# A change to a kernel

A Trainium2 kernel in raw Bass. Each change is traced through the code before it is run; then its result is given, and at the end why.

## The inputs

The reference program's inputs, by name, type and shape:

~~~text
L0_attn_x: float32 [2, 1024, 128]
L0_attn_Wq: float32 [128, 128]
L0_attn_Wk: float32 [128, 128]
L0_attn_Wv: float32 [128, 128]
L0_attn_Wbeta: float32 [128, 32]
L0_attn_bbeta: float32 [32]
L0_attn_Wo: float32 [128, 128]
L0_attn_bo: float32 [128]
L0_attn_ln_gamma: float32 [128]
L0_attn_ln_beta: float32 [128]
L0_ffn_router_w: float32 [8, 128]
L0_ffn_w1: float32 [8, 128, 512]
L0_ffn_w2: float32 [8, 512, 128]
L0_c: float32 [2, 128]
L0_wmod: float32 [128, 768]
~~~

## The kernel

This version passes the check below. Parts that the changes do not touch are left out, as marked.

~~~python
import numpy as np
import concourse.bass as bass
from concourse import mybir
from contextlib import ExitStack
F32 = mybir.dt.float32
BF16 = mybir.dt.bfloat16
U32 = mybir.dt.uint32
ALU = mybir.AluOpType
ACT = mybir.ActivationFunctionType
AX = mybir.AxisListType
P = 128
B, S, DM = 2, 1024, 128
H, DH, C = 16, 8, 2
HC = H * C
ROPE_HALF = DH // 2
NE, FF = 8, 512
TOPK = 2
NTOK = B * S
PAIRS = NTOK * TOPK
CAP = int(1.25 * PAIRS / NE) + 1
LN_EPS = 1e-5
DEN_EPS = 1e-6
LOGIT_MAX = float(np.log(0.999 / 0.001))
TG = 4
GPB = S // (TG * P)
GROUPS = B * GPB
BLK = 32
BPT = P // BLK
SUB = 8
NSUB = BLK // SUB
HG = 4
NHG = H // HG
E1 = DH + 1
HALF = H // 2
SW = HALF * E1
HP = BLK // (C * DH)
PW = HP * E1
NB = TG * BPT
GT = TG * P
RW = DM + 2
CM = CAP - 1
CT = CM // P
ARENA = 21248
ROWS = 12 * 512
FA = (CT + 1) // 2
CH = 1 + FA * P
NHALF = [(0, CH), (CH, CAP - CH)]
FT = FF // P
UPS = [(f, n) for n in range(2) for f in range(FT)]
UPS_A = FT + 1
def last_at(e):
    return CT - 2 if e < NE - 1 else FA - 1
# ... lines 53 to 60 left out
NCONST = _at
WALL = 3 * DM + HC
ROWV = 3 * DM + HC
def constants():
# ... lines 65 to 89 left out
    tab = lambda f: np.tile(f(ang).astype(np.float32).reshape(S // P, P, ROPE_HALF).transpose(1, 0, 2).reshape(P, -1), (1, B))
# ... lines 91 to 94 left out
    g, at = np.divmod(np.arange(GROUPS * TG * TOPK), TG * TOPK)
# ... lines 96 to 99 left out
OUT_ORDER = list(range(GROUPS))
POOL_OUT = OUT_ORDER[1::4]
VECTOR_OUT = [g for g in OUT_ORDER if g not in POOL_OUT]
class Event:
    def __init__(self, sem, per, ahead):
        self.sem, self.per, self.ahead = sem, per, per if ahead else 0
    def now(self, step, k=None):
        return step * self.per + (self.ahead + (self.per if k is None else k))
    def before(self, step, k=None):
        assert self.ahead
        return step * self.per + (self.per if k is None else k)
class Part:
    def __init__(self, g, step, lo, hi, banks):
        self.g, self.step, self.lo, self.hi = g, step, lo, hi
        self.n = hi - lo
        self.tiles = range(lo, hi)
        self.T_y, self.T_o, self.T_n, self.T_l, self.T_h = banks
        self.stats = 2 * (2 * lo + 1) if lo else 0
def program(nc, x_d, wall_d, wo_d, rows_d, rwt_d, w1_d, w2_d, ct_d, wmod_d, const_d, bo_d, out_d):
    x_v = x_d.rearrange("b (g t p) c -> (b g) p t c", t=TG, p=P)
    out_v = out_d.rearrange("b (g t p) c -> (b g) p t c", t=TG, p=P)
    disp_d = nc.dram_tensor("dispatched", [ROWS, RW], F32, kind="Internal").ap()
    pair_d = nc.dram_tensor("pair_out", [PAIRS + NTOK, DM], F32, kind="Internal").ap()
    pair_v = pair_d[0:PAIRS, :].rearrange("(g p n) c -> g p (n c)", g=GROUPS, p=P)
    token_v = pair_d[PAIRS:PAIRS + NTOK, :].rearrange("(g p n) c -> g p (n c)", g=GROUPS, p=P)
    def w1_v(e):
        return w1_d[bass.ds(e, 1), :, :].rearrange("e p f -> p (e f)")
    def w2_v(e):
        return w2_d[bass.ds(e, 1), :, :].rearrange("e (f p) h -> p (e f) h", p=P)
    ctx = ExitStack()
    with ctx:
        def sb(name, shape, dt=F32):
            return ctx.enter_context(nc.sbuf_tensor(name, shape, dt))
        def sem(name):
            return ctx.enter_context(nc.semaphore(name))
# ... lines 135 to 141 left out
        K = {n: const[:, s] for n, s in COL.items()}
# ... lines 143 to 181 left out
        X = sb("X", [P, GROUPS, TG * DM])
# ... lines 183 to 272 left out
        last_id = sb("last_id", [NE, 1])
        last_b = sb("last_b", [NE, 1])
        last_idx = sb("last_idx", [NE, 2], U32)
        ps = ctx.enter_context(nc.psum_tensor("ps", [P, 8, 512], F32))
        S_ps = ps[:, 0:NHG, 0:P]
        D_ps = ps[:, 0:NHG, P:2 * P]
        T4 = ps[:, 4, :]
        T5 = ps[:, 5, :]
        T6 = ps[:, 6, :]
        T7 = ps[:, 7, :]
        O_ps = ps[:, 6, 0:H * E1]
        Z_ps = ps[:, 4, 0:TG * HC]
        T7_top = ps[:, 7, 256:512]
# ... lines 286 to 349 left out
        w_done = event("weights_done", TG, "dve")
# ... lines 351 to 366 left out
        row_done = event("h2_rows", 2, "act")
        s_gated_h, s_resid = sem("gated_h2"), sem("input_with_gated_h2")
        lg_ps = event("logits_ps", 1)
        lg_done = event("logits_done", 1)
# ... lines 371 to 375 left out
        slot_steps = event("slot_steps", 6, "dve")
# ... lines 377 to 401 left out
        s_ys, s_yo = sem("pairs_combined"), sem("out_ready")
        s_pys, s_pyo = sem("pool_pairs_combined"), sem("pool_out_ready")
        s_out = sem("out_written")
        def made(n, a):
            return 2 * (n - 1) + a + 1
        def whole(g):
            return Part(g, g, 0, TG, (T6, T7, T4, T7_top, T4))
        half_a = Part(GROUPS - 1, GROUPS - 1, 0, TG - 1, (T4, T5, T4, T4, T5))
        half_b = Part(GROUPS - 1, GROUPS, TG - 1, TG, (T6, T7, T6, T6, T7))
        def rope_table(name, g, lo, hi):
            v = K[name].rearrange("p (g t d) -> p g t d", g=GROUPS, t=TG)[:, g, lo:hi, :]
            return v.unsqueeze(2).to_broadcast([P, hi - lo, 2 * H, ROPE_HALF])
        def proj_bank(g, t):
            return ps[:, 5 - t % 2 if g else 4 + t % 2, :]
        def row_bank(u, a):
            return ps[:, 6 + (u * CT + a) % 2, :]
        def rows_made(e, a):
            return a + 1 + (a > last_at(e))
# ... lines 420 to 424 left out
        def apart(eng):
            eng.sem_inc(s_apart, 1)
# ... lines 427 to 516 left out
            def rows_of(v, g):
                return v[:, bass.ds(g, 1), :].rearrange("p g (t c) -> p (g t) c", c=DM)
# ... lines 519 to 588 left out
        def _(act):
# ... lines 590 to 592 left out
            def input_inv_std(n, lo, hi):
                act.wait_ge(stats_a.sem, stats_a.now(hi - 2))
                a_.activation(log_ve[:, lo:hi], ve[:, lo:hi], ACT.Ln).then_inc(s_log, 1)
                act.wait_ge(s_log, n)
                a_.activation(rstd[:, lo:hi], log_ve[:, lo:hi], ACT.Exp, scale=-0.5).then_inc(s_rstd, 1)
            def inv_std(p, n):
                at = slice(p.lo, p.hi)
                act.wait_ge(stats_b.sem, stats_b.now(p.g, p.stats + (n + 1) * (2 * p.n + 1)))
                a_.activation(log_ve[:, 0, at], ve[:, 0, at], ACT.Ln).then_inc(log_done.sem, 1)
                act.wait_ge(log_done.sem, log_done.now(p.step, n + 1))
                a_.activation(rstd[:, 0, at], log_ve[:, 0, at], ACT.Exp, scale=-0.5).then_inc(rstd_done.sem, 1)
# ... lines 604 to 606 left out
            def rows_of(v, g):
                return v[:, bass.ds(g, 1), :].rearrange("p g (t c) -> p (g t) c", c=DM)
            def normalised(g):
                act.wait_ge(s_shift, min(g + 1, 3))
                at = bass.ds(g + 1, 1)
                for t in range(TG):
                    a_.activation(n1[:, t, :], rows_of(X, g)[:, t, :], ACT.Identity, bias=shift[:, at, t],
                                  scale=rstd[:, at, t]).then_inc(n1_done.sem, 1)
            def layer_input(g):
                act.wait_ge(n1T.sem, n1T.now(g))
                act.wait_ge(s_modc_sb, 3)
                if g:
                    act.wait_ge(keep_done.sem, keep_done.now(g - 1))
                a_.activation(hT[:], T5 if g else T4, ACT.Identity, bias=modc[:, 0, bass.ds(g, 1)], scale=modc[:, 1, bass.ds(g, 1)]).then_inc(hT_done.sem, 1)
            def projections(g):
                for t in range(TG):
                    act.wait_ge(proj.sem, proj.now(g, t + 1))
                    a_.copy(raw[:, t, :], proj_bank(g, t)[:, 0:3 * DM]).then_inc(raw_done.sem, 1)
            def softplus(g):
                act.wait_ge(zclamp.sem, zclamp.now(g))
                a_.activation(ze[:], zl[:], ACT.Exp, scale=-1.0).then_inc(zexp.sem, 1)
                act.wait_ge(zexp.sem, zexp.now(g))
                a_.activation(rate[:], ze[:], ACT.Ln, bias=1.0).then_inc(rate_done.sem, 1)
            def query_factors(g):
                act.wait_ge(expo_ps.sem, expo_ps.now(g))
                for i in range(NSUB):
                    f = a_.activation(fq[:, :, i], T4[:, 0:TG * HC], ACT.Exp, bias=K["qbias"][:, i:i + 1], scale=-1.0)
                f.then_inc(fq_done.sem, 1)
            def key_factors(g):
                act.wait_ge(expo_ps.sem, expo_ps.now(g))
                for i in range(NSUB):
                    f = a_.activation(fk[:].rearrange("p t h i -> p (t h) i")[:, :, i], T5[:, i * TG * HC:(i + 1) * TG * HC],
                                      ACT.Exp, bias=K["kbias"][:, i:i + 1])
                f.then_inc(fk_done.sem, 1)
            def block_factors(g):
                act.wait_ge(expo_ps.sem, expo_ps.now(g))
                a_.activation(ex[:, TG * HC:3 * TG * HC], T4[:, TG * HC:3 * TG * HC], ACT.Exp, scale=-1.0).then_inc(ex_done.sem, 1)
                if g >= 2:
                    act.wait_ge(st_done.sem, st_done.now(g - 2))
                a_.activation(dec[:, g % 2], T4[:, 3 * TG * HC:3 * TG * HC + TG * 2 * BPT], ACT.Exp, scale=-1.0).then_inc(dec_done.sem, 1)
            def feature_exp(g):
                act.wait_ge(rot_done.sem, rot_done.now(g))
                a_.activation(rexp[:], rot[:], ACT.Exp, bias=one_neg[:]).then_inc(rexp_done.sem, 1)
            def query_factors_T(g):
                act.wait_ge(tfq.sem, tfq.now(g))
                for j in range(HG):
                    f = a_.mul(fqx[:, :, :, j, :].rearrange("p t b s -> p (t b) s"),
                               T5.rearrange("p (n s) -> p n s", s=BLK), K["hmask"][:, j:j + 1])
                f.then_inc(fqx_done.sem, 1)
            def keys_T(g, bank=T4):
                act.wait_ge(tk.sem, tk.now(g))
                a_.copy(kT[:], bank).then_inc(kT_done.sem, 1)
            def values(g):
                act.wait_ge(s_dms, 1)
                act.wait_ge(raw_done.sem, raw_done.now(g))
                if g >= 2:
                    act.wait_ge(att_ps.sem, att_ps.now(g - 2))
                a_.copy(v1[:, g % 2, :, :, 0:DH], raw[:, :, 2 * DM:3 * DM].rearrange("p t (h d) -> p t h d", d=DH)).then_inc(v1_done.sem, 1)
            def block_values(g, lo=0, hi=BPT):
                act.wait_ge(v1_done.sem, v1_done.now(g))
                for j in range(lo, hi):
                    a_.mul(vx[:, g % 2, :, j, :], v1[:, g % 2].rearrange("p t h e -> p t (h e)"), K["blk"][:, j:j + 1]).then_inc(vx_done.sem, 1)
            def queries_T(g):
                for a, bank in enumerate((T4, T5)):
                    act.wait_ge(tqi.sem, tqi.now(g, a + 1))
                    a_.copy(qiT[:, a, :], bank).then_inc(qiT_done.sem, 1)
            def copy_scores(g, t):
                act.wait_ge(scored.sem, scored.now(g, t + 1))
                if t >= 2:
                    act.wait_ge(w_done.sem, w_done.now(g, t - 1))
                else:
                    act.wait_ge(w_done.sem, w_done.before(g, TG - 1 + t))
                a_.copy(s_sb[:, t % 2], S_ps).then_inc(s_copied.sem, 1)
            def output_T(p):
                act.wait_ge(yT_ps.sem, yT_ps.now(p.step))
                a_.copy(yT[:, p.lo * P:p.hi * P], p.T_y[:, p.lo * P:p.hi * P]).then_inc(yT_done.sem, 1)
            def second_input(p):
                act.wait_ge(n2T.sem, n2T.now(p.step))
                at = bass.ds(p.g, 1)
                a_.activation(h2T[:, p.lo * P:p.hi * P], p.T_n[:, p.lo * P:p.hi * P], ACT.Identity, bias=modc[:, 2, at], scale=modc[:, 3, at]).then_inc(h2T_done.sem, 1)
            def pair_rows(p):
                act.wait_ge(h2_ps.sem, h2_ps.now(p.step))
                for k in range(TOPK):
                    a_.copy(row[:, p.g, p.lo:p.hi, k, 0:DM], p.T_h.rearrange("p (t c) -> p t c", c=DM)[:, p.lo:p.hi]).then_inc(row_done.sem, 1)
            def gap(p):
                act.wait_ge(dl_done.sem, dl_done.now(p.step))
                a_.activation(de[:, p.lo:p.hi], dl[:, p.lo:p.hi], ACT.Exp).then_inc(de_done.sem, 1)
# ... lines 694 to 696 left out
                    act.wait_ge(s_bo, 16)
                a_.activation(h_keep[:], hT[:], ACT.Identity, bias=bo_col[:], scale=1.0).then_inc(keep_done.sem, 1)
            def act_body(g, more):
                n = g + 1
                m = g + 2
                if more:
                    projections(n)
                    values(n)
                    block_values(n, 0, 2)
                    feature_exp(n)
                    query_factors(n)
                    block_factors(n)
                copy_scores(g, 2)
                if more:
                    key_factors(n)
                copy_scores(g, 3)
                if more:
                    query_factors_T(n)
                    keys_T(n)
                    block_values(n, 2, BPT)
                    if m < GROUPS:
                        normalised(m)
                    output_T(whole(g))
                    queries_T(n)
                    act.wait_ge(o_ps.sem, o_ps.now(g))
                    kept_input(n)
                    inv_std(whole(g), 0)
                    copy_scores(n, 0)
                    if m < GROUPS:
                        layer_input(m)
                    copy_scores(n, 1)
                    inv_std(whole(g), 1)
                    if m < GROUPS:
                        softplus(m)
                    second_input(whole(g))
                    pair_rows(whole(g))
                    gap(whole(g))
                else:
                    output_T(half_a)
                    inv_std(half_a, 0)
                    inv_std(half_a, 1)
                    second_input(half_a)
                    output_T(half_b)
                    pair_rows(half_a)
                    gap(half_a)
                    inv_std(half_b, 0)
                    inv_std(half_b, 1)
                    second_input(half_b)
                    pair_rows(half_b)
                    gap(half_b)
            normalised(0)
            act.wait_ge(s_ms, 4)
            layer_input(0)
            softplus(0)
            projections(0)
            act.wait_ge(s_const, 16)
            values(0)
            block_values(0, 0, 1)
            feature_exp(0)
            query_factors(0)
            key_factors(0)
# ... lines 758 to 765 left out
            normalised(1)
            act.wait_ge(s_bo, 16)
            kept_input(0)
            layer_input(1)
            input_inv_std(3, 3, GROUPS + 1)
            softplus(1)
            for g in range(GROUPS - 1):
                act_body(g, True)
            act_body(GROUPS - 1, False)
            act.preload_act_table(ACT.Silu)
            for i in range(NE // 2):
                for u in range(2):
                    for k, (f, n) in enumerate(UPS):
                        c0, cn = NHALF[n]
                        act.wait_ge(up_ps[u].sem, up_ps[u].now(i, k + 1))
                        if k == 0:
                            act.wait_ge(r_ps[u].sem, r_ps[u].before(i))
                            act.wait_ge(last_done[u].sem, last_done[u].before(i))
                        a_.activation(hid[:, u, f, c0:c0 + cn], ps[:, k % 4, 0:cn], ACT.Silu).then_inc(hid_done[u].sem, 1)
        @block.vector
        def _(dve):
# ... lines 787 to 809 left out
            def rows_of(v, g):
                return v[:, bass.ds(g, 1), :].rearrange("p g (t c) -> p (g t) c", c=DM)
# ... lines 812 to 821 left out
            def rope_products(g, lo=0, hi=TG):
                dve.wait_ge(raw_done.sem, raw_done.now(g, hi))
                uv = raw[:, lo:hi, 0:2 * DM].rearrange("p t (h r d) -> p t h r d", r=2, d=ROPE_HALF)
                for n, (m_, r, name) in enumerate(((m1, 0, "cos"), (m2, 1, "sin"), (m3, 0, "sin"), (m4, 1, "cos"))):
                    v_.tensor_tensor(m_[:, lo:hi], uv[:, :, :, r, :], rope_table(name, g, lo, hi), ALU.mult).then_inc(rope_a.sem, hi - lo)
                    if n == 3 and hi == TG:
                        block_rates(g)
# ... lines 829 to 832 left out
            def rotated(g):
                dve.wait_ge(rope_a.sem, rope_a.now(g))
                flat = lambda m: m[:].rearrange("p t h d -> p (t h) d")
                rv = rot[:].rearrange("p t h (r d) -> p (t h) r d", d=ROPE_HALF)
                v_.scalar_tensor_tensor(rv[:, :, 0, :], flat(m1), 1.0, flat(m2), ALU.add, ALU.subtract).then_inc(rot_done.sem, 1)
                v_.scalar_tensor_tensor(rv[:, :, 1, :], flat(m3), 1.0, flat(m4), ALU.add, ALU.add).then_inc(rot_done.sem, 1)
            def features(g):
                dve.wait_ge(rexp_done.sem, rexp_done.now(g))
                v_.scalar_tensor_tensor(phi[:].rearrange("p t h d -> p (t h d)"), rexp[:].rearrange("p t h d -> p (t h d)"), 1.0,
                                        rot[:].rearrange("p t h d -> p (t h d)"), ALU.min, ALU.max).then_inc(phi_done.sem, 1)
            def decayed_queries(g):
                dve.wait_ge(phi_done.sem, phi_done.now(g))
                dve.wait_ge(ex_done.sem, ex_done.now(g))
                for t in range(TG):
                    f = ex[:, (TG + t) * HC:(TG + t + 1) * HC].rearrange("p (h c) -> p h c", c=C)
                    v_.tensor_tensor(qi[:, t], phi[:, t, 0:H, :].unsqueeze(2).to_broadcast([P, H, C, DH]),
                                     f.unsqueeze(3).to_broadcast([P, H, C, DH]), ALU.mult).then_inc(qi_done.sem, 1)
            def queries_T(g):
                dve.wait_ge(tq.sem, tq.now(g))
                for j in range(HG):
                    f = v_.tensor_scalar(qx[:, :, :, j, :].rearrange("p t b s -> p (t b) s"),
                                         T4.rearrange("p (n s) -> p n s", s=BLK), K["hmask"][:, j:j + 1], None, ALU.mult)
                f.then_inc(qx_done.sem, 1)
            def factors_T(g, bank=T5):
                dve.wait_ge(tfk.sem, tfk.now(g))
                v_.tensor_copy(fkT[:], bank).then_inc(fkT_done.sem, 1)
            def states(g, t, first=False):
                dve.wait_ge(u_ps.sem, u_ps.now(g, t + 1))
                for j in range(BPT):
                    n = BPT * t + j
                    for a in range(2):
                        if n:
                            dve.wait_ge(st_done.sem, st_done.now(g, made(n, a)))
                        elif first:
                            dve.wait_ge(s_state0, 1)
                            dve.wait_ge(dec_done.sem, dec_done.now(g))
                        else:
                            dve.wait_ge(carry_done.sem, carry_done.now(g - 1))
                            dve.wait_ge(dec_done.sem, dec_done.now(g))
                        if n == NB - 1 and a == 0:
                            dve.wait_ge(sbd_done.sem, sbd_done.now(g, 1))
                        at = (2 * t + a) * BPT + j
                        v_.scalar_tensor_tensor(state[:, (n + 1) % NB, a, :], state[:, n, a, :], dec[:, g % 2, at:at + 1],
                                                U_ps[:, a, j, :], ALU.mult, ALU.add).then_inc(st_done.sem, 1)
            def mask_states(g, t):
                dve.wait_ge(st_done.sem, st_done.now(g, made(BPT * t + BPT - 1, 1)))
                if t >= 2:
                    dve.wait_ge(att_ps.sem, att_ps.now(g, t - 1))
                else:
                    dve.wait_ge(att_ps.sem, att_ps.before(g, TG - 1 + t))
                pairs = [P, BPT * 2, SW // PW, PW]
                v_.tensor_tensor(sbd[:, t % 2].rearrange("p j a (h w) -> p (j a) h w", w=PW),
                                 state[:, BPT * t:BPT * (t + 1)].rearrange("p j a w -> p (j a) w").unsqueeze(2).to_broadcast(pairs),
                                 K["smask"].rearrange("p (h w) -> p h w", w=PW).unsqueeze(1).to_broadcast(pairs), ALU.mult).then_inc(sbd_done.sem, 1)
            def gated(g, t):
                dve.wait_ge(s_copied.sem, s_copied.now(g, t + 1))
                if t >= 2:
                    dve.wait_ge(att_ps.sem, att_ps.now(g, t - 1))
                else:
                    dve.wait_ge(att_ps.sem, att_ps.before(g, TG - 1 + t))
                v_.scalar_tensor_tensor(wts[:, t % 2].rearrange("p (a h) t -> p a (h t)", a=NHG), s_sb[:, t % 2], 0.0,
                                        D_ps, ALU.max, ALU.mult).then_inc(w_done.sem, 1)
            def normed(g, t):
                dve.wait_ge(att_ps.sem, att_ps.now(g, t + 1))
                ov_ = O_ps.rearrange("p (h e) -> p h e", e=E1)
                v_.tensor_scalar(den[:, t, :], ov_[:, :, DH], DEN_EPS, None, ALU.add).then_inc(den_done.sem, 1)
                dve.wait_ge(den_done.sem, den_done.now(g, t + 1))
                v_.reciprocal(rden[:, t, :], den[:, t, :]).then_inc(rden_done.sem, 1)
                dve.wait_ge(rden_done.sem, rden_done.now(g, t + 1))
                v_.tensor_tensor(y[:, t], ov_[:, :, 0:DH], rden[:, t, :].unsqueeze(2).to_broadcast([P, H, DH]), ALU.mult).then_inc(y_done.sem, 1)
            def own_norm(p):
                dve.wait_ge(o_ps.sem, o_ps.now(p.step))
                layernorm(p.T_o.rearrange("p (t c) -> p t c", c=DM), 0, stats_b.sem, stats_b.now(p.g, p.stats), p.lo, p.hi)
                ag = attn_g[:].rearrange("p b g c -> p (b g) c")[:, bass.ds(p.g, 1), :].rearrange("p a c -> p (a c)")
                for t in p.tiles:
                    v_.scalar_tensor_tensor(z3[:, t, :], p.T_o[:, t * P:(t + 1) * P], mv[:, 0, t, 0:1], ag, ALU.subtract, ALU.mult).then_inc(z3_done.sem, 1)
                dve.wait_ge(rstd_done.sem, rstd_done.now(p.step, 1))
                dve.wait_ge(xb_done.sem, xb_done.now(p.g))
                for t in p.tiles:
                    dve.wait_ge(z3_done.sem, z3_done.now(p.g, t + 1))
                    x_ = rows_of(X, p.g)[:, t, :]
                    v_.scalar_tensor_tensor(x_, z3[:, t, :], rstd[:, 0, t:t + 1], x_, ALU.mult, ALU.add).then_inc(x2_done.sem, 1)
            def second_statistics(p):
                layernorm(rows_of(X, p.g), 0, stats_b.sem, stats_b.now(p.g, p.stats + 2 * p.n + 1), p.lo, p.hi,
                          ready=lambda t: (x2_done.sem, x2_done.now(p.g, t + 1)))
            def second_norm(p):
                dve.wait_ge(rstd_done.sem, rstd_done.now(p.step, 2))
                for t in p.tiles:
                    v_.tensor_scalar(n2[:, t, :], rows_of(X, p.g)[:, t, :], mv[:, 0, t, 0:1], rstd[:, 0, t:t + 1], ALU.subtract, ALU.mult).then_inc(n2_done.sem, 1)
            def choice(p):
                at = slice(p.lo, p.hi)
                dve.wait_ge(lg_ps.sem, lg_ps.now(p.step))
                v_.tensor_copy(lg[:, at], p.T_l[:, 0:TG * NE].rearrange("p (t e) -> p t e", e=NE)[:, at]).then_inc(lg_done.sem, 1)
                dve.wait_ge(lg_done.sem, lg_done.now(p.step))
                apart(dve)
                for t in p.tiles:
                    v_.max(mx[:, t, :], lg[:, t, :]).then_inc(mx_done.sem, 1)
                for t in p.tiles:
                    dve.wait_ge(mx_done.sem, mx_done.now(p.g, t + 1))
                    apart(dve)
                    v_.max_index(ix[:, t, :], mx[:, t, :], lg[:, t, :]).then_inc(ix_done.sem, 1)
                v_.tensor_tensor(dl[:, at], mx[:, at, 1], mx[:, at, 0], ALU.subtract).then_inc(dl_done.sem, 1)
                dve.wait_ge(ix_done.sem, ix_done.now(p.g, p.hi))
                v_.tensor_copy(ef[:, at], ix[:, at, 0:TOPK]).then_inc(choice_steps.sem, 1)
                dve.wait_ge(choice_steps.sem, choice_steps.now(p.step, 1))
                v_.tensor_tensor(oh[:, at], K["iota"].unsqueeze(1).unsqueeze(1).to_broadcast([P, p.n, TOPK, NE]),
                                 ef[:, at].unsqueeze(3).to_broadcast([P, p.n, TOPK, NE]), ALU.is_equal).then_inc(choice_steps.sem, 1)
                dve.wait_ge(choice_steps.sem, choice_steps.now(p.step, 2))
                v_.tensor_tensor(msk[:, at], oh[:, at, 0, :], oh[:, at, 1, :], ALU.add).then_inc(choice_steps.sem, 1)
            def counted(p):
                dve.wait_ge(choice_steps.sem, choice_steps.now(p.step, 3))
                v_.tensor_reduce(group_count[:], msk[:, p.lo:p.hi].rearrange("p t e -> p e t"), AX.X, ALU.add).then_inc(count_done.sem, 1)
                dve.wait_ge(count_done.sem, count_done.now(p.step, 1))
                v_.tensor_tensor(pre[:, p.step + 1, :], pre[:, p.step, :], group_count[:], ALU.add).then_inc(count_done.sem, 1)
            def slot(p):
                at = slice(p.lo, p.hi)
                dve.wait_ge(rk_ps.sem, rk_ps.now(p.step))
                rkv = p.T_l[:, 64:64 + TG * NE].rearrange("p (t e) -> p t e", e=NE)
                v_.tensor_tensor(rm[:, at], oh[:, at], rkv[:, at].unsqueeze(2).to_broadcast([P, p.n, TOPK, NE]), ALU.mult).then_inc(slot_steps.sem, 1)
                dve.wait_ge(slot_steps.sem, slot_steps.now(p.step, 1))
                v_.tensor_reduce(rk[:, at], rm[:, at], AX.X, ALU.add).then_inc(slot_steps.sem, 1)
                dve.wait_ge(slot_steps.sem, slot_steps.now(p.step, 2))
                v_.tensor_scalar(ov[:, at], rk[:, at], float(CAP), 1e6, ALU.is_ge, ALU.mult).then_inc(slot_steps.sem, 1)
                v_.scalar_tensor_tensor(sl[:, at], ef[:, at], float(CAP), rk[:, at], ALU.mult, ALU.add).then_inc(slot_steps.sem, 1)
                dve.wait_ge(slot_steps.sem, slot_steps.now(p.step, 4))
                v_.tensor_tensor(idx[:, p.g, at], sl[:, at], ov[:, at], ALU.add).then_inc(idx_done.sem, 1)
            def weights(p):
                at = slice(p.lo, p.hi)
                dve.wait_ge(de_done.sem, de_done.now(p.step))
                v_.tensor_scalar(dp[:, at], de[:, at], 1.0, None, ALU.add).then_inc(slot_steps.sem, 1)
                dve.wait_ge(slot_steps.sem, slot_steps.now(p.step, 5))
                w_ = row[:, p.g, at, :, DM + 1]
                v_.reciprocal(w_[:, :, 0], dp[:, at]).then_inc(wrow_done.sem, 1)
                dve.wait_ge(wrow_done.sem, wrow_done.now(p.step, 1))
                v_.tensor_tensor(w_[:, :, 1], w_[:, :, 0], de[:, at], ALU.mult).then_inc(wrow_done.sem, 1)
                v_.scalar_tensor_tensor(shifted[:, at], ef[:, at], float(NE - 1), id_table("to_token", p), ALU.is_equal, ALU.mult).then_inc(slot_steps.sem, 1)
                dve.wait_ge(slot_steps.sem, slot_steps.now(p.step, 6))
                v_.tensor_tensor(row[:, p.g, at, :, DM:DM + 1].bitcast(U32).rearrange("p t k o -> p t (k o)"), shifted[:, at],
                                 id_table("pid", p), ALU.add).then_inc(prow_done.sem, 1)
# ... lines 972 to 999 left out
            def dve_body(g, more):
# ... lines 1001 to 1003 left out
                if more:
                    rope_products(n, 0, TG // 2)
                normed(g, 0)
                if more:
                    rope_products(n, TG // 2, TG)
                    rotated(n)
                states(g, 2)
                if more:
                    features(n)
                gated(g, 2)
                mask_states(g, 2)
                normed(g, 1)
                states(g, 3)
                mask_states(g, 3)
                gated(g, 3)
                if more:
                    queries_T(n)
                    normed(g, 2)
                    decayed_queries(n)
                    factors_T(n)
                    dve.wait_ge(st_done.sem, st_done.now(g))
                    v_.tensor_scalar(state[:, 0], state[:, 0], K["keep"][:, bass.ds(n, 1)], None, ALU.mult).then_inc(carry_done.sem, 1)
                    normed(g, 3)
                    own_norm(whole(g))
                    gated(n, 0)
                    states(n, 0)
                    second_statistics(whole(g))
                    mask_states(n, 0)
                    gated(n, 1)
                    if m < GROUPS:
                        clipped_logits(m)
                    states(n, 1)
                    second_norm(whole(g))
                    mask_states(n, 1)
                    choice(whole(g))
                    slot(whole(g))
                    weights(whole(g))
                    counted(whole(g))
                else:
                    normed(g, 2)
                    own_norm(half_a)
                    normed(g, 3)
                    second_statistics(half_a)
                    second_norm(half_a)
                    choice(half_a)
                    own_norm(half_b)
                    second_statistics(half_b)
                    slot(half_a)
                    second_norm(half_b)
                    counted(half_a)
                    weights(half_a)
                    choice(half_b)
                    slot(half_b)
                    weights(half_b)
            statistics(0)
            dve.wait_ge(s_c, 16)
            v_.tensor_scalar(c_s[:], cT[:], -80.0, None, ALU.max).then_inc(s_cs, 1)
            dve.wait_ge(s_ce, 1)
# ... lines 1062 to 1214 left out
        def _(pe):
# ... lines 1216 to 1227 left out
            def tr(out, in_, **kw):
                return nc.tensor.transpose(out, in_, ident[0:in_.shape[0], 0:in_.shape[0]])
            def keep_streaming(bank, n):
                for _ in range(n):
                    mm(bank.rearrange("p (n c) -> p n c", c=P), ident_b[:], later_b[:].unsqueeze(1).to_broadcast([P, 4, P]), start=True, stop=True)
# ... lines 1233 to 1245 left out
            def project(g, lo, hi):
                for t in range(lo, hi):
                    if t >= 2:
                        pe.wait_ge(raw_done.sem, raw_done.now(g, t - 1))
                    elif t and g < 2:
                        pe.wait_ge(zclamp.sem, zclamp.now(g))
                    elif t and g >= 2:
                        pe.wait_ge(row_done.sem, row_done.now(g - 2))
                    mm(proj_bank(g, t)[:, 0:3 * DM], hT[:, t * P:(t + 1) * P], wall[:, 0:3 * DM], start=True, stop=True).then_inc(proj.sem, 1)
            def exponents(g):
                pe.wait_ge(raw_done.sem, raw_done.now(g))
                pe.wait_ge(rate_done.sem, rate_done.now(g))
                rv = rate[:].rearrange("p t h -> p (t h)")
                mm(T4[:, 448:448 + BPT], rv, K["blk"], start=True, stop=True).then_inc(sum_ps.sem, 1)
                for i in range(NSUB):
                    f = mm(T5[:, i * TG * HC:(i + 1) * TG * HC], K["gk"][:, i * P:(i + 1) * P], rv, start=True, stop=True)
                f.then_inc(expo_ps.sem, 1)
                pe.wait_ge(sums_done.sem, sums_done.now(g))
                for i, n in enumerate(("own", "cq", "ck")):
                    mm(T4[:, i * TG * HC:(i + 1) * TG * HC], K[n], rv, start=True, stop=True)
                mm(T4[:, 3 * TG * HC:3 * TG * HC + TG * 2 * BPT], K["spread"], sums[:].rearrange("p a b -> p (a b)"),
                   start=True, stop=True).then_inc(expo_ps.sem, 1)
# ... lines 1268 to 1290 left out
            def decayed_query_T(g):
                pe.wait_ge(qi_done.sem, qi_done.now(g))
                pe.wait_ge(kT_done.sem, kT_done.now(g))
                pe.wait_ge(fkT_done.sem, fkT_done.now(g))
                for a in range(2):
                    for t in range(TG):
                        f = tr(ps[:, 4 + a, t * P:(t + 1) * P], qi[:, t, a * HALF:(a + 1) * HALF].rearrange("p h c d -> p (h c d)"))
                    f.then_inc(tqi.sem, 1)
            def attention(g, t):
                pe.wait_ge(y_done.sem, y_done.now(g, t) if t else y_done.before(g))
                pe.wait_ge(w_done.sem, w_done.now(g, t + 1))
                apart(pe)
                for h in range(H):
                    for j in range(BPT):
                        r = slice(j * BLK, (j + 1) * BLK)
                        mm(O_ps[r, h * E1:(h + 1) * E1], wts[r, t % 2, h, :], v1[r, g % 2, t, h, :], start=(h == 0), stop=False,
                           skip_group_check=True, tile_position=(j * BLK, j * BLK))
                if t == 0:
                    pe.wait_ge(qiT_done.sem, qiT_done.now(g))
                pe.wait_ge(sbd_done.sem, sbd_done.now(g, t + 1))
                for j in range(BPT):
                    for a in range(2):
                        f = mm(O_ps[j * BLK:(j + 1) * BLK, a * SW:(a + 1) * SW], qiT[:, a, t * P + j * BLK:t * P + (j + 1) * BLK],
                               sbd[:, t % 2, j, a, :], start=False, stop=True, skip_group_check=True, tile_position=(0, j * BLK))
                f.then_inc(att_ps.sem, 1)
            def adds(g, t, first=False):
                if t:
                    pe.wait_ge(st_done.sem, st_done.now(g, 2 * t * BPT))
                    if t == 2 and g:
                        pe.wait_ge(slot_steps.sem, slot_steps.before(g, 1))
                else:
                    if not first:
                        pe.wait_ge(z3_done.sem, z3_done.now(g - 1))
                    pe.wait_ge(vx_done.sem, vx_done.now(g))
                    pe.wait_ge(ks_done.sem, ks_done.now(g))
                for a in range(2):
                    for c in range(HALF // HP):
                        h = a * HALF + c * HP
                        f = mm(U_ps[c * 32:(c + 1) * 32, a, :, :], ks[:, t, h:h + HP].rearrange("p h c d -> p (h c d)"),
                               vx[:, g % 2, t, :, h * E1:h * E1 + PW], start=True, stop=True, tile_position=(0, c * 32))
                f.then_inc(u_ps.sem, 1)
            def scores(g, t):
                pe.wait_ge(w_done.sem, w_done.now(g, t) if t else w_done.before(g))
                apart(pe)
                def head_groups(w, j, st, mv_, **kw):
                    at = w * P
                    for hg in range(NHG):
                        r = slice(hg * 32, hg * 32 + 32)
                        f = mm(ps[j * BLK:(j + 1) * BLK, hg, at:at + P], st(r), mv_(r),
                               skip_group_check=True, tile_position=(hg * 32, j * BLK), **kw)
                    return f
                for hg in range(NHG):
                    mm(ps[:, hg, 0:P], ident_b[:], later_b[:], start=True, stop=False, skip_group_check=True)
                keys = lambda v, j: (lambda r: v[r, t * P + j * BLK:t * P + (j + 1) * BLK])
                queries = lambda v, j: (lambda r: v[r, t, j].rearrange("p h s -> p (h s)"))
                for j in range(BPT):
                    head_groups(0, j, keys(kT, j), queries(qx, j), start=False, stop=True)
                for j in range(BPT):
                    f = head_groups(1, j, keys(fkT, j), queries(fqx, j), start=True, stop=True)
                f.then_inc(scored.sem, 1)
# ... lines 1351 to 1353 left out
            def output_T(p):
                pe.wait_ge(y_done.sem, y_done.now(p.g, p.hi))
                for t in p.tiles:
                    f = tr(p.T_y[:, t * P:(t + 1) * P], y[:, t].rearrange("p h d -> p (h d)"))
                f.then_inc(yT_ps.sem, 1)
            def input_back(p):
                if p.T_o is T7:
                    pe.wait_ge(st_done.sem, st_done.now(p.g))
                pe.wait_ge(keep_done.sem, keep_done.now(p.g))
                for t in p.tiles:
                    mm(p.T_o[:, t * P:(t + 1) * P], h_keep[:, t * P:(t + 1) * P], ident, start=(t == p.lo), stop=False,
                       is_transpose=True, skip_group_check=True)
            def out_project(p):
                pe.wait_ge(yT_done.sem, yT_done.now(p.step))
                for t in p.tiles:
                    f = mm(p.T_o[:, t * P:(t + 1) * P], yT[:, t * P:(t + 1) * P], wo[:], start=False, stop=True,
                           skip_group_check=True)
                f.then_inc(o_ps.sem, 1)
            def second_T(p):
                for t in p.tiles:
                    pe.wait_ge(n2_done.sem, n2_done.now(p.g, t + 1))
                    f = tr(p.T_n[:, t * P:(t + 1) * P], n2[:, t, :])
                f.then_inc(n2T.sem, 1)
            def route(p):
                pe.wait_ge(h2T_done.sem, h2T_done.now(p.step))
                for t in p.tiles:
                    f = mm(p.T_l[:, t * NE:(t + 1) * NE], h2T[:, t * P:(t + 1) * P], rwt[:], start=True, stop=True)
                f.then_inc(lg_ps.sem, 1)
                for t in p.tiles:
                    f = tr(p.T_h[:, t * P:(t + 1) * P], h2T[:, t * P:(t + 1) * P])
                f.then_inc(h2_ps.sem, 1)
            def ranks(p):
                pe.wait_ge(lg_done.sem, lg_done.now(p.step))
                pe.wait_ge(choice_steps.sem, choice_steps.now(p.step, 3))
                if p.step:
                    pe.wait_ge(count_done.sem, count_done.now(p.step - 1))
                at = lambda t: p.T_l[:, 64 + t * NE:64 + p.hi * NE]
                mm(at(p.lo), tri_b[:], msk[:, p.lo:p.hi].rearrange("p t e -> p (t e)"), start=True, stop=False, skip_group_check=True)
                for t in range(p.lo, p.hi - 1):
                    mm(at(t + 1).rearrange("p (t e) -> p t e", e=NE), ones_b[:],
                       msk[:, t:t + 1, :].to_broadcast([P, p.hi - t - 1, NE]), start=False, stop=False, skip_group_check=True)
                mm(at(p.lo).rearrange("p (t e) -> p t e", e=NE), ones_b[:],
                   pre[:, p.step:p.step + 1, :].to_broadcast([P, p.n, NE]), start=False, stop=True, skip_group_check=True).then_inc(rk_ps.sem, 1)
            def pe_body(g, more):
                n, m = g + 1, g + 2
                if more:
                    project(n, 1, TG)
                adds(g, 2)
                scores(g, 2)
                if more:
                    exponents(n)
                attention(g, 1)
                adds(g, 3)
                scores(g, 3)
                if more:
                    query_T(n)
                    attention(g, 2)
                    key_T(n)
                    attention(g, 3)
                    input_back(whole(g))
                    output_T(whole(g))
                    decayed_query_T(n)
                    out_project(whole(g))
                    scores(n, 0)
                    pe.wait_ge(qiT_done.sem, qiT_done.now(n))
                    if m < GROUPS:
                        norm_T(m)
                    keep_streaming(T6, 3)
                    adds(n, 0)
                    keep_streaming(T6, 3)
# ... lines 1424 to 1430 left out
                        pe.wait_ge(zclamp.sem, zclamp.now(m))
                    keep_streaming(T4, 2)
                    second_T(whole(g))
                    if m < GROUPS:
                        project(m, 0, 1)
                    pe.wait_ge(w_done.sem, w_done.now(n, 2))
                    keep_streaming(ps[:, 0, :], 2)
                    route(whole(g))
                    if m == GROUPS:
                        keep_streaming(ps[:, 0, :], 3)
                    ranks(whole(g))
                else:
                    pe.wait_ge(row_done.sem, row_done.before(g))
                    attention(g, 2)
                    input_back(half_a)
                    pe.wait_ge(w_done.sem, w_done.now(g))
                    keep_streaming(ps[:, 0, :], 4)
                    output_T(half_a)
                    attention(g, 3)
                    out_project(half_a)
                    second_T(half_a)
                    input_back(half_b)
                    output_T(half_b)
                    route(half_a)
                    out_project(half_b)
                    ranks(half_a)
# ... lines 1457 to 1570 left out
_OUT = ((B, S, DM), "float32")
def kernel(**inputs):
# ... lines 1573 to 1590 left out
    args = [nc.dram_tensor(n, v.shape, mybir.dt.from_np(v.dtype), kind="ExternalInput").ap() for n, v in arrays.items()]
    out = nc.dram_tensor("out", _OUT[0], F32, kind="ExternalOutput").ap()
# ... lines 1593 to 1596 left out
~~~

## The check

Each version is built for the chip and then run in the instruction-level simulator with its race detector on. The run must end, and the outputs must be finite and agree with the reference within bounds. A version can fail by a data race, a semaphore race, a deadlock, NaN or inf, wrong values, a read of memory that it has not written, or a refusal by the build. The simulator fills memory that was never written with NaN and refuses most reads of bytes that still belong to an earlier tile.

## Change 1, to the kernel above

~~~diff
--- before.py
+++ after.py
@@ -113,7 +113,7 @@
         self.g, self.step, self.lo, self.hi = g, step, lo, hi
         self.n = hi - lo
         self.tiles = range(lo, hi)
-        self.T_y, self.T_o, self.T_n, self.T_l, self.T_h = banks
+        self.T_y, self.T_o, self.T_n, self.T_l, self.T_h, self.T_r = banks
         self.stats = 2 * (2 * lo + 1) if lo else 0
 def program(nc, x_d, wall_d, wo_d, rows_d, rwt_d, w1_d, w2_d, ct_d, wmod_d, const_d, bo_d, out_d):
     x_v = x_d.rearrange("b (g t p) c -> (b g) p t c", t=TG, p=P)
@@ -276,6 +276,7 @@
         ps = ctx.enter_context(nc.psum_tensor("ps", [P, 8, 512], F32))
         S_ps = ps[:, 0:NHG, 0:P]
         D_ps = ps[:, 0:NHG, P:2 * P]
+        T0 = ps[:, 0, :]
         T4 = ps[:, 4, :]
         T5 = ps[:, 5, :]
         T6 = ps[:, 6, :]
@@ -405,9 +406,9 @@
         def made(n, a):
             return 2 * (n - 1) + a + 1
         def whole(g):
-            return Part(g, g, 0, TG, (T6, T7, T4, T7_top, T4))
-        half_a = Part(GROUPS - 1, GROUPS - 1, 0, TG - 1, (T4, T5, T4, T4, T5))
-        half_b = Part(GROUPS - 1, GROUPS, TG - 1, TG, (T6, T7, T6, T6, T7))
+            return Part(g, g, 0, TG, (T6, T7, T4, T7_top, T0, T0))
+        half_a = Part(GROUPS - 1, GROUPS - 1, 0, TG // 2, (T4, T5, T4, T4, T5, T4))
+        half_b = Part(GROUPS - 1, GROUPS, TG // 2, TG, (T6, T7, T6, T6, T7, T6))
         def rope_table(name, g, lo, hi):
             v = K[name].rearrange("p (g t d) -> p g t d", g=GROUPS, t=TG)[:, g, lo:hi, :]
             return v.unsqueeze(2).to_broadcast([P, hi - lo, 2 * H, ROPE_HALF])
@@ -618,8 +619,8 @@
                 if g:
                     act.wait_ge(keep_done.sem, keep_done.now(g - 1))
                 a_.activation(hT[:], T5 if g else T4, ACT.Identity, bias=modc[:, 0, bass.ds(g, 1)], scale=modc[:, 1, bass.ds(g, 1)]).then_inc(hT_done.sem, 1)
-            def projections(g):
-                for t in range(TG):
+            def projections(g, lo, hi):
+                for t in range(lo, hi):
                     act.wait_ge(proj.sem, proj.now(g, t + 1))
                     a_.copy(raw[:, t, :], proj_bank(g, t)[:, 0:3 * DM]).then_inc(raw_done.sem, 1)
             def softplus(g):
@@ -700,22 +701,23 @@
                 n = g + 1
                 m = g + 2
                 if more:
-                    projections(n)
+                    projections(n, 1, TG)
                     values(n)
                     block_values(n, 0, 2)
+                copy_scores(g, 2)
+                if more:
                     feature_exp(n)
                     query_factors(n)
                     block_factors(n)
-                copy_scores(g, 2)
-                if more:
+                    copy_scores(g, 3)
                     key_factors(n)
-                copy_scores(g, 3)
-                if more:
                     query_factors_T(n)
                     keys_T(n)
                     block_values(n, 2, BPT)
                     if m < GROUPS:
                         normalised(m)
+                    if g:
+                        gap(whole(g - 1))
                     output_T(whole(g))
                     queries_T(n)
                     act.wait_ge(o_ps.sem, o_ps.now(g))
@@ -729,10 +731,14 @@
                     if m < GROUPS:
                         softplus(m)
                     second_input(whole(g))
+                    if m < GROUPS:
+                        projections(m, 0, 1)
                     pair_rows(whole(g))
-                    gap(whole(g))
+                    if m == GROUPS:
+                        gap(whole(g))
                 else:
                     output_T(half_a)
+                    copy_scores(g, 3)
                     inv_std(half_a, 0)
                     inv_std(half_a, 1)
                     second_input(half_a)
@@ -748,7 +754,7 @@
             act.wait_ge(s_ms, 4)
             layer_input(0)
             softplus(0)
-            projections(0)
+            projections(0, 0, TG)
             act.wait_ge(s_const, 16)
             values(0)
             block_values(0, 0, 1)
@@ -769,6 +775,7 @@
             layer_input(1)
             input_inv_std(3, 3, GROUPS + 1)
             softplus(1)
+            projections(1, 0, 1)
             for g in range(GROUPS - 1):
                 act_body(g, True)
             act_body(GROUPS - 1, False)
@@ -919,10 +926,12 @@
                 dve.wait_ge(rstd_done.sem, rstd_done.now(p.step, 2))
                 for t in p.tiles:
                     v_.tensor_scalar(n2[:, t, :], rows_of(X, p.g)[:, t, :], mv[:, 0, t, 0:1], rstd[:, 0, t:t + 1], ALU.subtract, ALU.mult).then_inc(n2_done.sem, 1)
-            def choice(p):
+            def kept_logits(p):
                 at = slice(p.lo, p.hi)
                 dve.wait_ge(lg_ps.sem, lg_ps.now(p.step))
                 v_.tensor_copy(lg[:, at], p.T_l[:, 0:TG * NE].rearrange("p (t e) -> p t e", e=NE)[:, at]).then_inc(lg_done.sem, 1)
+            def choice(p):
+                at = slice(p.lo, p.hi)
                 dve.wait_ge(lg_done.sem, lg_done.now(p.step))
                 apart(dve)
                 for t in p.tiles:
@@ -947,7 +956,7 @@
             def slot(p):
                 at = slice(p.lo, p.hi)
                 dve.wait_ge(rk_ps.sem, rk_ps.now(p.step))
-                rkv = p.T_l[:, 64:64 + TG * NE].rearrange("p (t e) -> p t e", e=NE)
+                rkv = p.T_r[:, 64:64 + TG * NE].rearrange("p (t e) -> p t e", e=NE)
                 v_.tensor_tensor(rm[:, at], oh[:, at], rkv[:, at].unsqueeze(2).to_broadcast([P, p.n, TOPK, NE]), ALU.mult).then_inc(slot_steps.sem, 1)
                 dve.wait_ge(slot_steps.sem, slot_steps.now(p.step, 1))
                 v_.tensor_reduce(rk[:, at], rm[:, at], AX.X, ALU.add).then_inc(slot_steps.sem, 1)
@@ -1007,23 +1016,32 @@
                 if more:
                     rope_products(n, TG // 2, TG)
                     rotated(n)
+                    gated(g, 2)
                 states(g, 2)
                 if more:
                     features(n)
-                gated(g, 2)
+                else:
+                    gated(g, 2)
                 mask_states(g, 2)
                 normed(g, 1)
+                if more:
+                    gated(g, 3)
+                    queries_T(n)
                 states(g, 3)
                 mask_states(g, 3)
-                gated(g, 3)
                 if more:
-                    queries_T(n)
                     normed(g, 2)
                     decayed_queries(n)
                     factors_T(n)
                     dve.wait_ge(st_done.sem, st_done.now(g))
                     v_.tensor_scalar(state[:, 0], state[:, 0], K["keep"][:, bass.ds(n, 1)], None, ALU.mult).then_inc(carry_done.sem, 1)
+                    if g:
+                        choice(whole(g - 1))
                     normed(g, 3)
+                    if g:
+                        slot(whole(g - 1))
+                        weights(whole(g - 1))
+                        counted(whole(g - 1))
                     own_norm(whole(g))
                     gated(n, 0)
                     states(n, 0)
@@ -1035,16 +1053,20 @@
                     states(n, 1)
                     second_norm(whole(g))
                     mask_states(n, 1)
-                    choice(whole(g))
-                    slot(whole(g))
-                    weights(whole(g))
-                    counted(whole(g))
+                    kept_logits(whole(g))
+                    if m == GROUPS:
+                        choice(whole(g))
+                        slot(whole(g))
+                        weights(whole(g))
+                        counted(whole(g))
                 else:
+                    gated(g, 3)
+                    own_norm(half_a)
                     normed(g, 2)
-                    own_norm(half_a)
-                    normed(g, 3)
                     second_statistics(half_a)
                     second_norm(half_a)
+                    normed(g, 3)
+                    kept_logits(half_a)
                     choice(half_a)
                     own_norm(half_b)
                     second_statistics(half_b)
@@ -1052,6 +1074,7 @@
                     second_norm(half_b)
                     counted(half_a)
                     weights(half_a)
+                    kept_logits(half_b)
                     choice(half_b)
                     slot(half_b)
                     weights(half_b)
@@ -1249,8 +1272,6 @@
                         pe.wait_ge(raw_done.sem, raw_done.now(g, t - 1))
                     elif t and g < 2:
                         pe.wait_ge(zclamp.sem, zclamp.now(g))
-                    elif t and g >= 2:
-                        pe.wait_ge(row_done.sem, row_done.now(g - 2))
                     mm(proj_bank(g, t)[:, 0:3 * DM], hT[:, t * P:(t + 1) * P], wall[:, 0:3 * DM], start=True, stop=True).then_inc(proj.sem, 1)
             def exponents(g):
                 pe.wait_ge(raw_done.sem, raw_done.now(g))
@@ -1317,7 +1338,7 @@
                 if t:
                     pe.wait_ge(st_done.sem, st_done.now(g, 2 * t * BPT))
                     if t == 2 and g:
-                        pe.wait_ge(slot_steps.sem, slot_steps.before(g, 1))
+                        pe.wait_ge(lg_done.sem, lg_done.now(g - 1))
                 else:
                     if not first:
                         pe.wait_ge(z3_done.sem, z3_done.now(g - 1))
@@ -1387,7 +1408,7 @@
                 pe.wait_ge(choice_steps.sem, choice_steps.now(p.step, 3))
                 if p.step:
                     pe.wait_ge(count_done.sem, count_done.now(p.step - 1))
-                at = lambda t: p.T_l[:, 64 + t * NE:64 + p.hi * NE]
+                at = lambda t: p.T_r[:, 64 + t * NE:64 + p.hi * NE]
                 mm(at(p.lo), tri_b[:], msk[:, p.lo:p.hi].rearrange("p t e -> p (t e)"), start=True, stop=False, skip_group_check=True)
                 for t in range(p.lo, p.hi - 1):
                     mm(at(t + 1).rearrange("p (t e) -> p t e", e=NE), ones_b[:],
@@ -1399,21 +1420,30 @@
                 if more:
                     project(n, 1, TG)
                 adds(g, 2)
+                pe.wait_ge(row_done.sem, row_done.before(g))
+                if g == GROUPS - 1:
+                    pe.wait_ge(slot_steps.sem, slot_steps.now(g - 1, 1))
                 scores(g, 2)
                 if more:
                     exponents(n)
                 attention(g, 1)
-                adds(g, 3)
-                scores(g, 3)
                 if more:
+                    scores(g, 3)
+                    adds(g, 3)
                     query_T(n)
                     attention(g, 2)
+                    pe.wait_ge(w_done.sem, w_done.now(g))
+                    keep_streaming(T0, 3)
                     key_T(n)
                     attention(g, 3)
                     input_back(whole(g))
                     output_T(whole(g))
+                    if g:
+                        ranks(whole(g - 1))
                     decayed_query_T(n)
                     out_project(whole(g))
+                    if g:
+                        pe.wait_ge(slot_steps.sem, slot_steps.now(g - 1, 1))
                     scores(n, 0)
                     pe.wait_ge(qiT_done.sem, qiT_done.now(n))
                     if m < GROUPS:
@@ -1434,20 +1464,21 @@
                     if m < GROUPS:
                         project(m, 0, 1)
                     pe.wait_ge(w_done.sem, w_done.now(n, 2))
-                    keep_streaming(ps[:, 0, :], 2)
+                    keep_streaming(ps[:, 1, :], 2)
                     route(whole(g))
                     if m == GROUPS:
-                        keep_streaming(ps[:, 0, :], 3)
-                    ranks(whole(g))
+                        keep_streaming(ps[:, 1, :], 3)
+                        ranks(whole(g))
                 else:
-                    pe.wait_ge(row_done.sem, row_done.before(g))
+                    adds(g, 3)
+                    input_back(half_a)
+                    output_T(half_a)
+                    scores(g, 3)
+                    out_project(half_a)
                     attention(g, 2)
-                    input_back(half_a)
                     pe.wait_ge(w_done.sem, w_done.now(g))
                     keep_streaming(ps[:, 0, :], 4)
-                    output_T(half_a)
                     attention(g, 3)
-                    out_project(half_a)
                     second_T(half_a)
                     input_back(half_b)
                     output_T(half_b)
~~~

### Trace

1. The diff, in order.
 - `Part` gains a sixth bank, `T_r`. `T0 = ps[:, 0, :]` is PSUM bank 0, which `S_ps` and `D_ps` also use.
 - `whole(g)`: `T_h` moves from T4 to T0; `T_r` is T0; `T_l` stays T7_top. The halves become tiles 0..1 and 2..3.
 - ACT: `projections(g, lo, hi)` is split, with tile 0 drained one body earlier (`raw`, `raw_done`). `copy_scores`, `key_factors` and `gap` move.
 - DVE: `choice` loses its first copy to `kept_logits`. `slot` reads `T_r`. `gated`, `queries_T`, `choice`, `slot`, `weights` and `counted` move.
 - PE: `project` loses its `row_done` wait; `adds` waits on `lg_done`; `ranks` writes `T_r`. `pe_body` gets `row_done` and `slot_steps` waits, moved `ranks`, and streaming into banks 0 and 1. The last group is reordered.

2. Sizes: GPB = 1024/512 = 2, so GROUPS = 4. Bodies 0, 1, 2 have `more`; body 3 does not. `m == GROUPS` holds in body 2 only.

3. Do the halves' statistics counts still meet? half_a has n = 2 and uses two passes of 5 increments, 10 in all. half_b has lo = 2, so `stats = 2 * (2 * lo + 1)` = 10. They agree. Tiles 0..1 and 2..3 cover all four, so counts such as `y_done.now(p.g, p.hi)` take `p.hi` = 2 and 4.

4. Can early `projections(m, 0, 1)` overwrite `raw[:, 0]` still being read? In body g it waits on `proj.now(m, 1)`. PE issues that matmul after `second_T(whole(g))`, hence after `n2_done`. On DVE, `second_norm` comes after `rotated(n)`, which waits for all of `rope_a`. The ACT reader `values(n)` is earlier on ACT's own queue, and ACT's wait on `v1_done` in `block_values(n, 0, 2)` comes between it and this write. In the prologue, `feature_exp(0)` has already waited on `rot_done`. PE's prologue is left out, but the old body 0 began by waiting for that same tile 0 at the same point. No fault here.

5. Is the `row_done` wait removed from `project` still needed for T4? With t = 1 and g >= 2, `proj_bank` gives T4. `pair_rows` now reads T0, so T4 last held `T_n`, read by `second_input`. `route` waits on `h2T_done` before the next body's `project(n, 1, TG)`. T4 is free.

6. T7 between `adds` and the logits: does `lg_done.now(g - 1)` suffice in `adds(g, 2)`? `T_l` is read only by `kept_logits`, which increments `lg_done`, and ranks have left T7. `input_back(whole(g))` into T7 comes later on PE. Enough.

7. Deadlock in a middle body, g = 1.
 - PE: `scores(1,2)` waits `row_done.before(1)` = 4, reached by `pair_rows(whole(0))` in ACT's body 0. `scores(1,3)` needs `gated(1,2)`, which DVE issues before `states(1,2)`. `adds(1,3)` needs `st_done` from `states(1,2)`, before DVE's `queries_T(2)`.
 - DVE: `choice(whole(0))` needs lg from body 0. `slot` needs `ranks(whole(0))`, which PE issues after `attention(1,3)` and `output_T`. The latter needs `normed(1,3)`, placed before `slot`.
 - ACT: `gap(whole(0))` needs `dl_done` from `choice`, and `choice` needs nothing ACT issues after `gap`. `weights` then has its `de_done`.
 
 The printed lines contain no cycle. Pool's `dispatch` and `keys_decayed` are left out, so their order is not judged.

8. Last body on DVE and PE: `own_norm(half_a)` needs `out_project(half_a)`, issued after `scores(3,3)`. That needs `gated(3,2)`, which is earlier. ACT's `output_T(half_a)` precedes `copy_scores(3,3)`, and `gated(3,3)` precedes `own_norm(half_a)`. T5 is not written between `input_back(half_a)` and `out_project(half_a)`, so its accumulation survives. This order advances.

9. Deferred ranks in T0, body 2: `ranks(whole(1))` follows `pe.wait_ge(w_done.sem, w_done.now(g))`, so scores in bank 0 are consumed. It also follows the `row_done.before(2)` wait, so `pair_rows(whole(1))` is finished. `scores(3,0)` then waits `slot_steps.now(1, 1)` = 6 + 6 + 1 = 13, the increment on `slot`'s read of T0. Both sides are ordered.

10. The other call: `if m == GROUPS:` in body 2, `ranks(whole(2))`, with `T_r` and `T_h` both T0. What holds bank 0 then? `route(whole(2))` has just done `tr(p.T_h[:, t * P:(t + 1) * P], ...)` into columns 0..511. ACT's `pair_rows(whole(2))` waits on `h2_ps` and makes two copies from T0, each incrementing `row_done`. `ranks(whole(2))` writes T0 columns 64 to 95, inside tile 0's rows.

11. Does anything make `ranks(whole(2))` wait for those copies? Its waits are `lg_done.now(2)`, `choice_steps.now(2, 3)` and `count_done.now(1)`. All are DVE increments.
 - `kept_logits(whole(2))` waits only on `lg_ps`, signalled before the `T_h` transposes.
 - `choice(whole(2))` waits on `lg_done`, `mx_done`, `ix_done` and `choice_steps`, and on nothing from ACT.
 - DVE's last ACT-dependent step before them is `second_norm` through `rstd_done`, which ACT produces before `second_input` and `pair_rows`.
 - Between `route` and `ranks`, PE issues only `keep_streaming(ps[:, 1, :], 3)`, in another bank and with no wait.
 - `row_done.before(3)` comes in body 3, after `ranks`. The omitted PE lines of this body stand before `route`, so they cannot wait for copies that need `h2_ps`.

 The PE write and the ACT reads are therefore unordered on the same bytes. In the old code `T_h` was T4 and the ranks were in T7_top, so the pair did not meet.

12. How severe is it? The Trainium skill's PSUM page says a TensorE write and a ScalarE read of one bank and quadrant at the same time raise a collision and corrupt the read, whichever columns they touch. `choice` is a long DVE chain, so the copies may usually finish first. That is timing, and no semaphore states it.

13. Is the same pair open in the last group? half_a has `T_h` = T5 and `T_r` = T4; half_b has T7 and T6. Those differ, so only `ranks(whole(2))` is exposed.

14. Weighing: the counts, T4, T7, `raw` and the deferred ranks all close. The unordered pair on PSUM bank 0 in body 2 is present on every schedule as far as a race detector can see. Wrong values would need unlucky timing, and a deadlock has support only from unseen Pool lines. The forecast is a data race between `ranks(whole(2))` on PE and `pair_rows(whole(2))` on ACT.

Verdict before the run: it fails with a data race (chance of passing: 6 in 100).

### Result

The version failed with a data race.

~~~text
PsumBankConflict: PSUM bank conflict (core 0): PE WRITE(ps) and the earlier Activation READ(ps) both use PSUM bank 0, partitions 0-31, and nothing orders them: the earlier instruction is Activation instruction #187 and engine PE is only synchronized with Activation instructions through #185.
Prior Instruction I-934 : ACT TensorCopy out=[dt.float32@row_set+2210:[[4160, 128], [260, 4], [1, 128]]] in=[dt.float32@ps_set:[[4096, 128], [1, 512]]]  update:S[h2_rows]++1
Current Instruction I-4817 :  PE Matmult wait:S[group_counted]>=4 out=[dt.float32@ps_set+64:[[4096, 128], [1, 32]]] in=[dt.bfloat16@msk_set:[[32, 128], [1, 32]], dt.bfloat16@tri_b_set:[[128, 128], [1, 128]]] start_tensor_calc=True stop_tensor_calc=False tile_size=(128, 128) tile_position=(0, 0) 
~~~

## Trying a fix

Step 11 found this fault: I-4817, writing `ps+64`, is the first matmul of `ranks(whole(2))`, with `group_counted>=4` from `count_done.now(1)`. I-934, Activation #187, is the second `pair_rows(whole(2))` copy, at row offset 2210 = 2*1040 + 130. PE needs `row_done.now(2)` = 8.

~~~diff
--- before.py
+++ after.py
@@ -1469,4 +1469,5 @@
                     if m == GROUPS:
                         keep_streaming(ps[:, 1, :], 3)
+                        pe.wait_ge(row_done.sem, row_done.now(g))
                         ranks(whole(g))
                 else:
~~~

Both copies increment `h2_rows`, so a wait for 8 orders all T0 reads before the rank matmuls, and through `rk_ps` before `slot` reads the bank. The copies need only `h2_ps`, which `route` signals earlier on PE, and ACT reaches them before `gap`; no cycle appears. Deferred ranks are already covered by the wait before `scores`. The remaining risk is a second fault in left-out lines, likely Pool's, hidden by this one. Chance of passing: 85 in 100.

The patched version passed the check.

The run confirms that the one added wait clears the report and lets the check pass; the patched version was not run on a chip. It cures the fault, giving up only the overlap of `pair_rows(whole(2))` with `ranks(whole(2))` and the PE work queued behind it. Body 3's `row_done.before(3)` asks for the same 8, too late for these ranks. Moving them to another bank is untested. The forecast's "likely Pool's" was a guess at left-out lines.

## Why change 1 failed

The rule comes from the message and the Trainium skill's PSUM page: two engines that use one PSUM bank and quadrant must be ordered. Before the change `T_h` was T4 and the ranks went to T7_top, so the banks differed. A chip is exposed too: an overlap raises a collision and spoils the read, and columns 64 to 95 could be overwritten before they are copied. How often they overlap was not run.

The trace in hindsight. The forecast was right. Steps 10 and 11 decided it: the shared `T0`, then the list of `ranks`' waits, all DVE increments. The recounts hold: 10 statistics increments per half, `row_done.before(1)` = 4, `slot_steps.now(1, 1)` = 13, columns 64 to 95.

The patched version keeps the reordered bodies and adds only one wait, so the orders of steps 7 and 8 finish and the accesses of steps 4, 5, 6 and 9 raise no report in the simulator. Step 6 rested on an unprinted line, since the bank of `U_ps` is not shown. Step 7 left Pool's order open, and step 12's "may usually finish first" is a guess. The trace named no second fault, and the run of the patched version showed none.

To carry over. When a change moves uses of PSUM by two engines into one bank and quadrant, check each call site of the later use, including the special last iteration, for a wait, direct or through another engine, that orders it after the other engine's earlier use.
